# A change to a kernel

A Trainium2 kernel in Tile. Each change is traced through the code before it is run; then its result is given, and at the end why.

## The inputs

From the reference program:

~~~python
kernel_name = 'mk_adaln_attn_ffn_d1_seqx_r4_d3fd16'
~~~

The reference program's inputs, by name, type and shape:

~~~text
x: float32 [4, 512, 512]
fside_BxSxS_0: float32 [4, 512, 512]
cond_512: float32 [4, 128]
L0_cond_w: float32 [512]
L0_cond_u: float32 [512]
L0_attn_W_qkvz: float32 [12288, 512]
L0_attn_W_ba: float32 [64, 512]
L0_attn_conv_w: float32 [8192, 4]
L0_attn_dt_bias: float32 [32]
L0_attn_A_log: float32 [32]
L0_attn_norm_w: float32 [128]
L0_attn_W_out: float32 [512, 4096]
L0_cond2_w: float32 [512]
L0_cond2_u: float32 [512]
L0_ffn_weight: float32 [512, 512]
L0_ffn_bias: float32 [512]
~~~

## The kernel

This version passes the check below. Parts that the changes do not touch are left out, as marked.

~~~python
from contextlib import ExitStack
import concourse.bass as bass
import concourse.tile as tile
from concourse import mybir
from concourse.masks import make_identity
from concourse._compat import with_exitstack
F32 = mybir.dt.float32
I32 = mybir.dt.int32
AF = mybir.ActivationFunctionType
ALU = mybir.AluOpType
AX = mybir.AxisListType
PSUM = bass.MemoryType.PSUM
P = 128
EPS = 1e-6
BS = 32
GROUP = 4
AHEAD = 6
def bc(ap, axis, n):
    ap = ap.unsqueeze(axis)
    shape = list(ap.shape)
    shape[axis] = n
    return ap.to_broadcast(shape)
def backwards(ap):
    (ps, pn), (fs, fn) = ap.ap
    return bass.AP(ap.tensor, ap.offset + fs * (fn - 1), [[ps, pn], [-fs, fn]])
# ... lines 26 to 46 left out
):
    nc = tc.nc
    B, S, D = x.shape
    HV = A_log.shape[0]
    HQ = HV // 2
    HD = norm_w.shape[0]
    KT = D // P
    NC = S // P
    SLAB = 6 * HD
    NT = B * S
    class InOrder:
        def __init__(self, engine):
            self.engine = engine
        def __getattr__(self, name):
            op = getattr(self.engine, name)
            return lambda *args, **kw: tc.keep_in_program_order(op(*args, **kw))
    V, A, G, T, Q = (InOrder(e) for e in (nc.vector, nc.scalar, nc.gpsimd, nc.tensor, nc.sync))
    NB = P // BS
    NM = 2 * NC
    NU = B * HQ
    const = ctx.enter_context(tc.tile_pool(name="const", bufs=1))
    dram = ctx.enter_context(tc.tile_pool(name="dram", bufs=1, space=bass.MemoryType.DRAM))
    pp = ctx.enter_context(tc.tile_pool(name="pp", bufs=1, space=PSUM))
    banks = {"pp": 2, "pj": 3, "inv": 1, "st": 2}
    def bank(tag, name):
        return pp.tile([P, 512], F32, tag=tag, name=name, bufs=banks[tag])
    ident = const.tile([P, P], F32, name="ident")
    make_identity(nc, ident)
    ones = const.tile([P, P], F32, name="ones")
    G.memset(ones, 1.0)
    tri_le = const.tile([P, P], F32, name="tri_le")
# ... lines 78 to 82 left out
    tri_gt = const.tile([P, P], F32, name="tri_gt")
# ... lines 84 to 88 left out
    FAR = 1e30
    inv_t, inv_n = [], []
    for i in range(2):
        t = const.tile([P, NM, P], F32, name=f"inv_t{i}")
        G.memset(t, 0.0)
        inv_t.append(t)
        t = const.tile([2 * BS, NM, 3 * BS], F32, name=f"inv_n{i}")
        G.memset(t, 0.0)
        inv_n.append(t)
    wu = const.tile([P, 4, KT], F32, name="wu")
    for n, v in enumerate((w1, w2, u1, u2)):
        Q.dma_start(out=wu[:, n, :], in_=v.rearrange("(n p) -> p n", p=P))
    alog = const.tile([P, HV], F32, name="alog")
    Q.dma_start(out=alog, in_=A_log.partition_broadcast(P))
    dtb = const.tile([P, HV], F32, name="dtb")
    Q.dma_start(out=dtb, in_=dt_bias.partition_broadcast(P))
    nw = const.tile([P, 1], F32, name="nw")
    Q.dma_start(out=nw, in_=norm_w.rearrange("(p o) -> p o", o=1))
    base2 = dram.tile([B, KT, P, S], F32, name="base2")
    x1 = dram.tile([B, P, NC, D], F32, name="x1")
    wsc = dram.tile([HQ, SLAB // P, P, KT * P], F32, name="wsc")
    wosc = dram.tile([HQ, 2, P, D], F32, name="wosc")
    NG = (NU + GROUP - 1) // GROUP
    gsc = dram.tile([B, HQ, NC * 2 * P], F32, name="gsc")
    blocks_m = dram.tile([NG, GROUP, NB, NM, BS, BS], F32, name="blocks_m")
    blocks_n = dram.tile([NG, GROUP, NB, NM, BS, BS], F32, name="blocks_n")
    blocks_t = dram.tile([NG, GROUP, NB, NM, BS, BS], F32, name="blocks_t")
    with ExitStack() as main:
        bp = main.enter_context(tc.tile_pool(name="bp", bufs=2))
        wkp = main.enter_context(tc.tile_pool(name="wk", bufs=1))
        ld = main.enter_context(tc.tile_pool(name="ld", bufs=4))
        wp = main.enter_context(tc.tile_pool(name="wp", bufs=1))
        kp = main.enter_context(tc.tile_pool(name="kp", bufs=AHEAD + 2))
        mp = main.enter_context(tc.tile_pool(name="mp", bufs=AHEAD + 1))
        sp = main.enter_context(tc.tile_pool(name="sp", bufs=1))
        u1p = main.enter_context(tc.tile_pool(name="u1", bufs=1))
        u2p = main.enter_context(tc.tile_pool(name="u2", bufs=2))
        sm = main.enter_context(tc.tile_pool(name="sm", bufs=4))
        xs, cT, beta, gsum, eg = {}, {}, {}, {}, {}
        units = {}
        def unit(n):
            return (*divmod(n, HQ), units.setdefault(n, {}))
        first_raw = {}
        xs[0] = bp.tile([P, NC, D], F32, tag="x", name="x_0")
        for cb in range(KT):
            at = slice(cb * P, (cb + 1) * P)
            raw = ld.tile([P, NC, P], F32, tag="raw", name=f"raw_k_first_{cb}")
            for t, src in ((raw, fside), (xs[0][:, :, at], x)):
                A.dma_start(out=t, in_=src[0, :, at].rearrange("(c p) d -> p c d", p=P))
            first_raw[cb] = raw
        tf = const.tile([P, B], F32, name="tf")
        with tc.tile_pool(name="tcond", bufs=1) as tp:
            tcond = tp.tile([P, B, cond.shape[1]], F32, name="tcond")
# ... lines 142 to 146 left out
        half_tf = const.tile([P, B], F32, name="half_tf")
        V.tensor_scalar(half_tf, tf, 0.5, 0.5, ALU.mult, ALU.add)
        scale = const.tile([P, B], F32, name="scale")
        V.tensor_scalar(scale, tf, 0.2, 0.8, ALU.mult, ALU.add)
        ew = const.tile([P, 2, KT], F32, name="ew")
        A.activation(ew, wu[:, 0:2, :], AF.Exp)
        A.activation(ew, ew, AF.Exp, scale=-1.0)
        decay = const.tile([P, 2, KT, B], F32, name="decay")
        for n in range(2):
            V.tensor_tensor(decay[:, n], bc(ew[:, n, :], 2, B), bc(half_tf, 1, KT), ALU.mult)
        nea = const.tile([P, HV], F32, name="nea")
        A.activation(nea, alog, AF.Exp)
        V.tensor_scalar_mul(nea, nea, -1.0)
        def load_slice(w):
            b, d = w["b"], slice(w["cb"] * P, (w["cb"] + 1) * P)
            raw = w["raw"] = ld.tile([P, NC, P], F32, tag="raw", name=f"raw_{w['name']}")
            Q.dma_start(out=raw, in_=fside[b, :, d].rearrange("(c p) d -> p c d", p=P))
            if w["n"] == 0 and w["cb"] == 0:
                xs[b] = bp.tile([P, NC, D], F32, tag="x", name=f"x_{b}")
                Q.dma_start(out=xs[b], in_=x[b].rearrange("(c p) d -> p c d", p=P))
        def turn_slice(w, what):
            if what == "x" and w["n"]:
                return
            d = slice(w["cb"] * P, (w["cb"] + 1) * P)
            ps = w["ps_" + what] = bank("pj", f"ps_{what}_{w['name']}")
            for c in range(NC):
                raw = w["raw"][:, c, :] if what == "k" else xs[w["b"]][:, c, d]
                T.transpose(ps[:, c * P : (c + 1) * P], raw, ident)
        def wkv_start(n, b, cb, homes=None):
            w = {"n": n, "b": b, "cb": cb, "name": f"{n}_{b}_{cb}"}
            def tile_of(what):
                pool, tag = (homes or {}).get(what, (wkp, what))
                return pool.tile([P, S], F32, tag=tag, name=f"{what}_{w['name']}")
            w["tile"] = tile_of
            if n == 0 and cb == 0:
                cT[b] = bp.tile([P, KT, S], F32, tag="cT", name=f"cT_{b}")
            return w
        def wkv_copy(w):
            w["k"] = w["tile"]("k")
            A.copy(w["k"], w["ps_k"])
        def wkv_bound(w):
            n, cb, k = w["n"], w["cb"], w["k"]
            w["ek"] = w["tile"]("ek")
            V.tensor_scalar_min(w["ek"], k, 30.0)
            w["d"] = w["tile"]("d")
            V.tensor_scalar(w["d"], k, wu[:, 2 + n, cb : cb + 1], 30.0, ALU.add, ALU.min)
        def wkv_exp(w):
            A.activation(w["ek"], w["ek"], AF.Exp)
            A.activation(w["d"], w["d"], AF.Exp)
        def wkv_x(w):
            if w["n"] == 0:
                b, cb = w["b"], w["cb"]
                A.activation(cT[b][:, cb], w["ps_x"], AF.Exp, scale=-1.0)
        def wkv_mix(w):
            w["ekv"] = w["tile"]("ekv")
            G.tensor_tensor(w["ekv"], w["ek"], w["k"], ALU.mult)
            G.tensor_tensor(w["d"], w["d"], w["ek"], ALU.subtract)
        def wkv_scan(w, what, back):
            n, b, cb = w["n"], w["b"], w["cb"]
            dec = decay[:, n, cb, b : b + 1].to_broadcast([P, S])
            src = w["ek" if what == "d" else "ekv"]
            tag = "b" if back else {"d": "f", "n": "ek"}[what]
            t = w["tile"](tag)
            if back:
                V.tensor_tensor_scan(
                    backwards(t[:, :]), dec, backwards(src[:, :]), 0.0, ALU.mult, ALU.add
                )
            else:
                V.tensor_tensor_scan(t, dec, src, 0.0, ALU.mult, ALU.add)
            w[what + ("b" if back else "f")] = t
        def wkv_sum(w, what):
            f = w[what + "f"]
            G.tensor_tensor(f, f, w[what + "b"], ALU.add)
            if what == "n":
                G.tensor_tensor(w["d"], w["d"], w["k"], ALU.mult)
            G.tensor_tensor(f, f, w["d"], ALU.add)
        def wkv_under(w):
            den = w["df"]
            V.tensor_scalar_max(den, den, 1e-8)
            if w["n"] == 0:
                e = cT[w["b"]][:, w["cb"]]
                V.scalar_tensor_tensor(den, e, 1.0, den, ALU.add, ALU.mult)
        def wkv_over(w):
            V.reciprocal(w["df"], w["df"])
        def wkv_end(w):
            n, b, cb, num = w["n"], w["b"], w["cb"], w["nf"]
            dst = cT[b][:, cb] if n == 0 else num
            V.scalar_tensor_tensor(dst, num, scale[:, b : b + 1], w["df"], ALU.mult, ALU.mult)
            if n == 1:
                Q.dma_start(out=base2[b, cb], in_=num)
        def gates_product(g):
            b = g["b"]
            ps = bank("pj", f"ps_ba_{b}")
            ba = ps[:, : NC * 2 * HV].rearrange("p (c o) -> p c o", c=NC)
            for c in range(NC):
                for k in range(KT):
                    T.matmul(
                        ba[:, c, :], lhsT=cT[b][:, k, c * P : (c + 1) * P],
                        rhs=wbaT[:, k, :], start=(k == 0), stop=(k == KT - 1),
                    )
            g["ba"] = ps[:, : NC * 2 * HV].rearrange("p (c q f r) -> p c q f r", c=NC, f=2, r=2)
        def gates_tile(g, name, tag):
            t = wkp.tile([P, S], F32, tag=tag, name=f"sp_{name}_{g['b']}")
            return t[:, : NC * HV].rearrange("p (c h) -> p c h", c=NC)
        def gates_exp(g):
            b, ba = g["b"], g["ba"]
            beta[b] = bt = bp.tile([P, NC, HV], F32, tag="beta", name=f"beta_{b}")
# ... lines 254 to 281 left out
        def gates_sum(g):
            n = NC * HV
            ps = g["ps"] = bank("pj", f"ps_g_{g['b']}")
            flat = g["y"].rearrange("p c h -> p (c h)")
            for i, lhsT in enumerate((tri_le, tri_gt, ones)):
                T.matmul(ps[:, i * n : (i + 1) * n], lhsT=lhsT, rhs=flat, start=True, stop=True)
        def gates_keep(g):
            b, n, ps = g["b"], NC * HV, g["ps"]
            eg[b] = bp.tile([P, 3, NC, HV], F32, tag="eg", name=f"eg_{b}")
            A.activation(eg[b].rearrange("p a c h -> p (a c h)"), ps[:, : 3 * n], AF.Exp)
            gsum[b] = bp.tile([P, 2, NC, HV], F32, tag="gsum", name=f"gsum_{b}")
# ... lines 293 to 295 left out
            g["flat"] = wkp.tile([P, S], F32, tag="ekv", name=f"sp_f_{b}")
# ... lines 297 to 300 left out
        def gates_turn(g):
            g["pt"] = bank("pj", f"ps_gt_{g['b']}")
            T.transpose(g["pt"][: NC * HV, :P], g["flat"][:, : NC * HV], ident)
        def gates_rows(g):
            b, n = g["b"], NC * HV
            rows = wkp.tile([P, S], F32, tag="d", name=f"sp_r_{b}")
            A.copy(rows[:n, :P], g["pt"][:n, :P])
            Q.dma_start(out=gsc[b].rearrange("q (x t) -> (q x) t", t=P), in_=rows[:n, :P])
        def slab_start(n, r, home=None):
            b, hq, u = unit(n)
            tag, bufs = {0: ("wx", 3), 1: ("wk", 1), 2: ("wx", 3), 3: ("wx", 3)}.get(r, ("wz", 1))
            if home is not None:
                w = home.rearrange("p (k o) -> p k o", k=KT)
            elif r == 5:
                w = u["w4"]
            else:
                w = wp.tile([P, KT, (2 if r == 4 else 1) * P], F32, tag=tag, bufs=bufs, name=f"w_{n}_{r}")
            u[f"w{r}"] = w
            part = u[f"wpart{r}"] = w[:, :, P:] if r == 5 else w[:, :, :P]
            if b:
                Q.dma_start(out=part, in_=wsc[hq, r].rearrange("p (k o) -> p k o", k=KT))
                return
            raw = u[f"wraw{r}"] = ld.tile([P, D], F32, tag="raw", name=f"wraw_{n}_{r}")
            row = hq * SLAB + r * P
            Q.dma_start(out=raw, in_=W_qkvz[row : row + P, :])
        def slab_turn(n, r):
            b, hq, u = unit(n)
            if b == 0:
                ps = u[f"wps{r}"] = bank("pj", f"ps_w_{n}_{r}")
                for k in range(KT):
                    T.transpose(
                        ps[:, k * P : (k + 1) * P], u[f"wraw{r}"][:, k * P : (k + 1) * P], ident
                    )
        def slab_end(n, r):
            b, hq, u = unit(n)
            if b == 0:
                part = u[f"wpart{r}"]
                A.copy(part, u[f"wps{r}"].rearrange("p (k o) -> p k o", k=KT))
                if B > 1:
                    Q.dma_start(out=wsc[hq, r].rearrange("p (k o) -> p k o", k=KT), in_=part)
        def out_start(n, h):
            b, hq, u = unit(n)
            w = u[f"wo{h}"] = wp.tile([P, D], F32, tag="wo", bufs=2, name=f"wo_{n}_{h}")
            if b:
                Q.dma_start(out=w, in_=wosc[hq, h])
                return
            raw = u[f"woraw{h}"] = ld.tile([P, KT, P], F32, tag="raw", name=f"woraw_{n}_{h}")
            f = (2 * hq + h) * HD
            Q.dma_start(out=raw, in_=W_out[:, f : f + HD].rearrange("(n p) f -> p n f", p=P))
        def out_turn(n, h):
            b, hq, u = unit(n)
            if b == 0:
                ps = u[f"wops{h}"] = bank("pj", f"ps_wo_{n}_{h}")
                for k in range(KT):
                    T.transpose(ps[:, k * P : (k + 1) * P], u[f"woraw{h}"][:, k, :], ident)
        def out_end(n, h):
            b, hq, u = unit(n)
            if b == 0:
                A.activation(u[f"wo{h}"], u[f"wops{h}"], AF.Copy, scale=nw)
                if B > 1:
                    Q.dma_start(out=wosc[hq, h], in_=u[f"wo{h}"])
        def project(n, r, half):
            b, hq, u = unit(n)
            if half == 0:
                u[f"pp{r}"] = bank("pp", f"ps_p_{n}_{r}")
            for k in (2 * half, 2 * half + 1):
                T.matmul(
                    u[f"pp{r}"], lhsT=u[f"w{r}"][:, k, :], rhs=cT[b][:, k, :], start=(k == 0),
                    stop=(k == KT - 1),
                )
        def tap(n, r, back):
# ... lines 372 to 374 left out
            if back == 0:
                u[f"y{r}"] = y = u2p.tile([P, S], F32, tag="y", name=f"y_{n}_{r}")
# ... lines 377 to 383 left out
        def taps(n, r):
            for back in (1, 2, 3):
                tap(n, r, back)
        def silu(n, r):
            b, hq, u = unit(n)
            pool, tag = {0: (u2p, "q"), 1: (kp, "k"), 2: (u1p, "v"), 3: (u1p, "v")}[r]
            u[f"x{r}"] = pool.tile([P, S], F32, tag=tag, name=f"{tag}_{n}_{r}")
            A.activation(u[f"x{r}"], u[f"y{r}"], AF.Silu)
        def square(n, r):
            b, hq, u = unit(n)
            sq = u[f"sq{r}"] = u2p.tile([P, S], F32, tag="y", name=f"sq_{n}_{r}")
            A.activation(sq, u[f"x{r}"], AF.Square)
        def norms(n, r):
            b, hq, u = unit(n)
            ps = u[f"psn{r}"] = bank("pj", f"psn_{n}_{r}")
            for c in range(NC):
                T.matmul(
                    ps[c * 32 : (c + 1) * 32, :P], lhsT=ones[:, :32],
                    rhs=u[f"sq{r}"][:, c * P : (c + 1) * P], start=True, stop=True,
                )
        def norms_copy(n, r):
            b, hq, u = unit(n)
            t = u[f"sn{r}"] = sm.tile([P, P], F32, tag="sn", bufs=2, name=f"sn_{n}_{r}")
            A.copy(t, u[f"psn{r}"][:, :P])
        def norms_turn(n, r):
            b, hq, u = unit(n)
            ps = bank("pj", f"pss_{n}_{r}")
            T.transpose(ps[:, :P], u[f"sn{r}"], ident)
            u[f"pss{r}"] = ps[:, : P : P // NC]
        def root_start(v, n, name):
            y = sm.tile([P, n], F32, tag=f"rs_y{n}", name=f"rs_y_{name}")
            t = sm.tile([P, n], F32, tag=f"rs_t{n}", name=f"rs_t_{name}")
            V.tensor_single_scalar(t.bitcast(I32), v.bitcast(I32), 1, ALU.logical_shift_right)
            V.tensor_scalar(
                y.bitcast(I32), t.bitcast(I32), -1.0, float(0x5F3759DF), ALU.mult, ALU.add
            )
            return v, y, t
        def root(v, y, t):
            for _ in range(3):
                G.tensor_tensor(t, y, y, ALU.mult)
                G.tensor_tensor(t, t, v, ALU.mult)
                G.tensor_scalar(t, t, -0.5, 1.5, ALU.mult, ALU.add)
                G.tensor_tensor(y, y, t, ALU.mult)
        def gap_load(n, what):
            b, hq, u = unit(n)
            pool, tag = {"d": (mp, "M"), "t": (u2p, "at")}[what]
            dk = u[what] = pool.tile([P, NM, P], F32, tag=tag, name=f"dk{what}_{n}")
            Q.dma_start(
                out=dk.rearrange("p m t -> p (m t)"), in_=gsc[b, hq].partition_broadcast(P)
            )
        def gap_mask(n, what):
            dk = units[n][what]
            sign = 1 if what == "d" else -1
            G.affine_select(
                out=dk, in_=dk, compare_op=ALU.is_gt if sign > 0 else ALU.is_ge, fill=sign * FAR,
                base=0, pattern=[[0, NM], [-sign, P]], channel_multiplier=sign,
            )
        def gap_exp(n, what, part):
            b, hq, u = unit(n)
            dk = u[what]
            sign = 0 if what == "d" else 1
            for m in range(part * NM // 2, (part + 1) * NM // 2):
                A.activation(
                    dk[:, m, :], dk[:, m, :], AF.Exp, scale=2.0 * sign - 1.0,
                    bias=gsum[b][:, sign, m // 2, 2 * hq + m % 2 : 2 * hq + m % 2 + 1],
                )
        def key_norm(n):
            b, hq, u = unit(n)
            kn = sm.tile([P, NC], F32, tag="kn", name=f"kn_{n}")
            V.tensor_scalar_add(kn, u["pss1"], HD * EPS)
            u["kroot"] = root_start(kn, NC, f"k_{n}")
            u["rk"] = u["kroot"][1]
        def key_root(n):
            root(*units[n]["kroot"])
            key_factors(n)
        def key_factors(n):
            b, hq, u = unit(n)
            hs = slice(2 * hq, 2 * hq + 2)
            rk = u["rk"]
            br = u["br"] = kp.tile([P, NC, 2], F32, tag="br", name=f"br_{n}")
            G.tensor_tensor(br, beta[b][:, :, hs], bc(rk, 2, 2), ALU.mult)
            nbr = u["nbr"] = kp.tile([P, NC, 2], F32, tag="nbr", name=f"nbr_{n}")
            G.tensor_tensor(nbr, br, bc(rk, 2, 2), ALU.mult)
            G.tensor_scalar(nbr, nbr, -1.0, None, ALU.mult)
            nbe = u["nbe"] = kp.tile([P, NC, 2], F32, tag="nbe", name=f"nbe_{n}")
            G.tensor_tensor(nbe, nbr, eg[b][:, 0, :, hs], ALU.mult)
        def key_pairs(n):
            b, hq, u = unit(n)
            ps = u["kk"] = bank("inv", f"ps_kk_{n}").rearrange("p (c t) -> p c t", t=P)
            for c in range(NC):
                k = u["x1"][:, c * P : (c + 1) * P]
                T.matmul(ps[:, c], lhsT=k, rhs=k, start=True, stop=True)
        def key_matrix(n, part):
            b, hq, u = unit(n)
            M = u["d"]
            for c in (2 * part, 2 * part + 1):
                for h in range(2):
                    m = 2 * c + h
                    V.scalar_tensor_tensor(
                        M[:, m, :], u["kk"][:, c, :], u["nbr"][:, c, h : h + 1], M[:, m, :],
                        ALU.mult, ALU.mult,
                    )
        def key_blocks(n):
            M = units[n]["d"]
            g, i = divmod(n, GROUP)
            for d in range(NB):
                at = slice(d * BS, (d + 1) * BS)
                Q.dma_start(
                    out=blocks_m[g, i, d].rearrange("m i j -> i m j"), in_=M[at, :, at]
                )
        ROWS = "u d m i j -> (u d m) (i j)"
        group = {}
        def group_size(g):
            return min(GROUP, NU - g * GROUP) * NB * NM
        def group_load(g):
            size = group_size(g)
            L = group[g] = sp.tile([P, BS, BS], F32, tag="L", name=f"L_{g}")
            Q.dma_start(
                out=L[:size].rearrange("p i j -> p (i j)"), in_=blocks_m[g].rearrange(ROWS)[:size]
            )
        def group_step(g, j, E=G):
            size, L = group_size(g), group[g]
            left = BS - 1 - j
            t = sp.tile([P, BS * BS // 4], F32, tag="t", name=f"t_{g}_{j}")
            t = t[:, : left * j].rearrange("p (i j) -> p i j", j=j)
            E.tensor_tensor(
                t[:size], bc(L[:size, j + 1 :, j], 2, j), bc(L[:size, j, :j], 1, left), ALU.mult
            )
            E.tensor_tensor(L[:size, j + 1 :, :j], L[:size, j + 1 :, :j], t[:size], ALU.add)
            if j == BS - 2:
                E.memset(L.rearrange("p i j -> p (i j)")[:size, :: BS + 1], 1.0)
        def group_end(g):
            size, L = group_size(g), group.pop(g)
            Lt = sp.tile([P, BS, BS], F32, tag="Lt", name=f"Lt_{g}")
            A.copy(Lt[:size], L[:size].rearrange("p i j -> p j i"))
            for there, t in ((blocks_n, L), (blocks_t, Lt)):
                Q.dma_start(
                    out=there[g].rearrange(ROWS)[:size],
                    in_=t[:size].rearrange("p i j -> p (i j)"),
                )
        b0, b1, b2, b3 = (slice(d * BS, (d + 1) * BS) for d in range(NB))
        lo, hi = slice(0, 2 * BS), slice(2 * BS, 4 * BS)
        def inverse_load(n):
            b, hq, u = unit(n)
            Tt, Tn = u["Tt"], u["Tn"] = inv_t[n % 2], inv_n[n % 2]
            g, i = divmod(n, GROUP)
            for d, at in enumerate((b0, b1, b2, b3)):
                Q.dma_start(
                    out=Tt[at, :, at], in_=blocks_t[g, i, d].rearrange("m i j -> i m j")
                )
                if d < 3:
                    Q.dma_start(
                        out=Tn[b1 if d else b0, :, at],
                        in_=blocks_n[g, i, d].rearrange("m i j -> i m j"),
                    )
        def by_matrix(name):
            return bank("inv", name).rearrange("p (m t) -> p m t", m=NM)
        def inverse_1(n):
            b, hq, u = unit(n)
            M, Tt = u["d"], u["Tt"]
            ps = u["i"] = by_matrix(f"ps_i_{n}")
            for m in range(NM):
                for to, up, dn in ((b0, b0, b1), (b1, b2, b3)):
                    T.matmul(
                        ps[to, m, :BS], lhsT=M[dn, m, up], rhs=Tt[dn, m, dn], start=True, stop=True
                    )
        def inverse_1_end(n):
            b, hq, u = unit(n)
            u["nv"] = u1p.tile([2 * BS, NM, BS], F32, tag="nv", name=f"nv_{n}")
            V.tensor_copy(u["nv"], u["i"][lo, :, :BS])
        def inverse_2(n):
            b, hq, u = unit(n)
            Tn, nv = u["Tn"], u["nv"]
            ps = u["i"] = by_matrix(f"ps_j_{n}")
            for m in range(NM):
                for to, at, col in ((b0, b0, b0), (b2, b1, b2)):
                    T.matmul(
                        ps[to, m, :BS], lhsT=Tn[at, m, col], rhs=nv[at, m, :], start=True, stop=True
                    )
                T.matmul(
                    ps[b1, m, :BS], lhsT=nv[b0, m, :], rhs=Tn[b0, m, b0], start=True, stop=True
                )
        def inverse_2_end(n):
            b, hq, u = unit(n)
            Tt, Tn, ps = u["Tt"], u["Tn"], u["i"]
            V.tensor_copy(Tt[b2, :, b3], ps[b2, :, :BS])
            V.tensor_copy(Tn[b1, :, b0], ps[b1, :, :BS])
            V.tensor_copy(Tt[b0, :, b1], ps[b0, :, :BS])
        def inverse_3(n):
            b, hq, u = unit(n)
            ps = u["i"] = by_matrix(f"ps_i4_{n}")
            for m in range(NM):
                T.matmul(
                    ps[lo, m, :], lhsT=u["d"][hi, m, lo], rhs=u["Tt"][hi, m, hi],
                    start=True, stop=True,
                )
        def inverse_3_end(n):
            b, hq, u = unit(n)
            u["nw"] = u1p.tile([2 * BS, NM, 2 * BS], F32, tag="nw", name=f"nw_{n}")
            V.tensor_copy(u["nw"], u["i"][lo])
        def inverse_4(n):
            b, hq, u = unit(n)
            ps = u["i"] = by_matrix(f"ps_j4_{n}")
            for m in range(NM):
                T.matmul(
                    ps[lo, m, :], lhsT=u["Tn"][:, m, lo], rhs=u["nw"][:, m, :], start=True, stop=True
                )
        def inverse_4_end(n):
            b, hq, u = unit(n)
            V.tensor_copy(u["Tt"][lo, :, hi], u["i"][lo])
        def turn(n, r):
            b, hq, u = unit(n)
            ps = u[f"turn{r}"] = bank("pj", f"ps_{'kt' if r == 1 else 'v'}_{n}_{r}")
            for c in range(NC):
                tok = slice(c * P, (c + 1) * P)
                T.transpose(ps[:, tok], u[f"x{r}"][:, tok], ident)
        def turn_end(n, r):
            b, hq, u = unit(n)
            ps = u[f"turn{r}"]
            if r == 1:
                kt = u["kt"] = u1p.tile([P, NC, P], F32, tag="kt", name=f"kt_{n}")
                A.copy(kt.rearrange("p c d -> p (c d)"), ps)
                return
            if r == 2:
                u["vb"] = u2p.tile([P, NC, 2, HD], F32, tag="vb", name=f"vb_{n}")
# ... lines 609 to 613 left out
        def queries(n):
            b, hq, u = unit(n)
            ps = u["kq"] = bank("inv", f"ps_kq_{n}").rearrange("p (c t) -> p c t", t=P)
            for c in range(NC):
                tok = slice(c * P, (c + 1) * P)
                T.matmul(ps[:, c], lhsT=u["x1"][:, tok], rhs=u["x0"][:, tok], start=True, stop=True)
        def queries_end(n, part):
            b, hq, u = unit(n)
            two = u["t"][:, 4 * part : 4 * part + 4].rearrange("p (c h) t -> p c h t", c=2)
            V.tensor_tensor(two, bc(u["kq"][:, 2 * part : 2 * part + 2], 2, 2), two, ALU.mult)
        def query_norm(n):
            b, hq, u = unit(n)
            u["qe"] = sm.tile([P, NC], F32, tag="qe", name=f"qe_{n}")
            V.tensor_scalar(
                u["qe"], u["pss0"], HD * EPS, float(HD) * HD * EPS * EPS, ALU.mult, ALU.add
            )
        def z_product(n, j, half):
            b, hq, u = unit(n)
            if half == 0:
                u[f"z{j}"] = bank("pp", f"ps_z_{n}_{j}")
            c = 2 * j + half
            for k in range(KT):
                T.matmul(
                    u[f"z{j}"][:, half * 2 * HD : (half + 1) * 2 * HD],
                    lhsT=cT[b][:, k, c * P : (c + 1) * P], rhs=u["w4"][:, k, :],
                    start=(k == 0), stop=(k == KT - 1),
                )
        def z_silu(n, j):
            b, hq, u = unit(n)
            if j == 0:
                u["nz"] = u1p.tile([P, NC, 2, HD], F32, tag="nz", name=f"nz_{n}")
            A.activation(
                u["nz"][:, 2 * j : 2 * j + 2].rearrange("p c h d -> p (c h d)"), u[f"z{j}"], AF.Silu
            )
        def factor(n, what, c, h):
            b, hq, _ = unit(n)
            return eg[b][:, what, c, 2 * hq + h : 2 * hq + h + 1]
        def chunk_r(n, c):
            b, hq, u = unit(n)
            tok = slice(c * P, (c + 1) * P)
            ps = u["s"] = bank("st", f"ps_s_{n}_{c}").rearrange("p (n h d) -> p n h d", n=2, h=2)
            for i in (1, 0):
                T.matmul(ps[:, i], lhsT=u[f"x{i}"][:, tok], rhs=u["state"], start=True, stop=True)
        def chunk_r_end(n, c):
            b, hq, u = unit(n)
            u["r"] = u1p.tile([P, 2, HD], F32, tag="r", name=f"r_{n}_{c}")
            for h in range(2):
                V.scalar_tensor_tensor(
                    u["r"][:, h, :], u["s"][:, 1, h, :], u["nbe"][:, c, h : h + 1],
                    u["vb"][:, c, h, :], ALU.mult, ALU.add,
                )
        def chunk_q_end(n, c):
            b, hq, u = unit(n)
            u["qs"] = u1p.tile([P, 2, HD], F32, tag="qs", name=f"qs_{n}_{c}")
            for h in range(2):
                A.activation(
                    u["qs"][:, h, :], u["s"][:, 0, h, :], AF.Copy, scale=factor(n, 0, c, h)
                )
        def chunk_w(n, c):
            b, hq, u = unit(n)
            r = u["r"] if c else u["vb"][:, 0]
            u["pw"] = bank("st", f"ps_w_{n}_{c}").rearrange("p (n d) -> p n d", n=4)
            for h in range(2):
                T.matmul(
                    u["pw"][:, h, :], lhsT=u["Tt"][:, 2 * c + h, :], rhs=r[:, h, :],
                    start=True, stop=True,
                )
        def chunk_w_end(n, c):
            b, hq, u = unit(n)
            if c < NC - 1:
                u["wd"] = u2p.tile([P, 2, HD], F32, tag="wd", name=f"wd_{n}_{c}")
                for h in range(2):
                    A.activation(
                        u["wd"][:, h, :], u["pw"][:, h, :], AF.Copy, scale=factor(n, 1, c, h)
                    )
            u["w"] = u2p.tile([P, 2, HD], F32, tag="w", name=f"w_{n}_{c}")
            A.copy(u["w"], u["pw"][:, 0:2, :])
        def chunk_t(n, c):
            b, hq, u = unit(n)
            if c < NC - 1:
                u["pst"] = bank("st", f"ps_st_{n}_{c}").rearrange("p (n d) -> p n d", n=4)
                T.matmul(
                    u["pst"][:, 0:2, :], lhsT=u["kt"][:, c, :], rhs=u["wd"], start=True, stop=True
                )
            u["po"] = bank("st", f"ps_o_{n}_{c}").rearrange("p (n d) -> p n d", n=4)
            for h in range(2):
                T.matmul(
                    u["po"][:, h, :], lhsT=u["t"][:, 2 * c + h, :], rhs=u["w"][:, h, :],
                    start=True, stop=True,
                )
        def chunk_t_end(n, c):
            b, hq, u = unit(n)
            if c == 0:
                u["o"] = u2p.tile([P, NC, 2, HD], F32, tag="o", name=f"o_{n}")
                u["ms"] = sm.tile([P, NC, 2], F32, tag="ms", name=f"ms_{n}")
            if c < NC - 1:
                new = u2p.tile([P, 2, HD], F32, tag="state", name=f"state_{n}_{c}")
                if c:
                    for h in range(2):
# ... lines 713 to 715 left out
                        )
                else:
                    V.tensor_copy(new, u["pst"][:, 0:2, :])
                u["state"] = new
            if c:
                V.tensor_tensor(u["o"][:, c], u["po"][:, 0:2, :], u["qs"], ALU.add)
            else:
                V.tensor_copy(u["o"][:, c], u["po"][:, 0:2, :])
        def chunk_squares(n, c):
            b, hq, u = unit(n)
            for h in range(2):
                junk = u1p.tile([P, HD], F32, tag="junk", name=f"junk_{n}_{c}_{h}")
                A.activation(
                    junk, u["o"][:, c, h, :], AF.Square, accum_out=u["ms"][:, c, h : h + 1]
                )
        def out_norm(n):
            b, hq, u = unit(n)
            V.scalar_tensor_tensor(u["ms"], u["ms"], 1.0 / HD, bc(u["qe"], 2, 2), ALU.mult, ALU.add)
            u["oroot"] = root_start(u["ms"].rearrange("p c h -> p (c h)"), 2 * NC, f"o_{n}")
        def out_root(n):
            root(*units[n]["oroot"])
        def out_scale(n, h):
            b, hq, u = unit(n)
            f = u["oroot"][1]
            for c in range(NC):
                o = u["o"][:, c, h, :]
                V.scalar_tensor_tensor(
                    o, o, f[:, 2 * c + h : 2 * c + h + 1], u["nz"][:, c, h, :], ALU.mult, ALU.mult
                )
        def head_turn(n, h):
            b, hq, u = unit(n)
            ps = u["ps_h"] = bank("pj", f"ps_h_{n}_{h}")
            for c in range(NC):
                T.transpose(ps[:, c * P : (c + 1) * P], u["o"][:, c, h, :], ident)
        def head_end(n, h):
            b, hq, u = unit(n)
            if h == 0:
                u["hT"] = u1p.tile([P, 2, S], F32, tag="hT", name=f"hT_{n}")
            A.copy(u["hT"][:, h, :], u["ps_h"])
        def out_product(n, c):
            b, hq, u = unit(n)
            ps = u[f"out{c}"] = bank("pj", f"ps_out_{n}_{c}")
            for h in range(2):
                T.matmul(
                    ps, lhsT=u["hT"][:, h, c * P : (c + 1) * P], rhs=u[f"wo{h}"],
                    start=(h == 0), stop=(h == 1),
                )
        def out_add(n, c):
            b, hq, u = unit(n)
            V.tensor_tensor(xs[b][:, c], xs[b][:, c], u[f"out{c}"], ALU.add)
            if c == NC - 1:
                if hq == HQ - 1 and b < B - 1:
                    Q.dma_start(out=x1[b], in_=xs.pop(b))
                del units[n]
        last = {}
        def last_tile(what, shape, home):
            pool, tag = home
            last[what] = pool.tile(shape, F32, tag=tag, name=f"last_{what}")
        def last_start():
            last_tile("bias", [P, D], (kp, "k"))
            Q.dma_start(out=last["bias"], in_=ffn_b.partition_broadcast(P))
            last_tile("w", [P, KT, D], (bp, "cT"))
            last_tile("x", [P, NC, D], (bp, "x"))
        def fw_load(n):
            w = last["fw", n] = ld.tile([P, D], F32, tag="raw", name=f"fw_{n}")
            Q.dma_start(out=w, in_=ffn_w[n * P : (n + 1) * P, :])
        def fw_abs(n):
            ab = last["fa", n] = ld.tile([P, D], F32, tag="raw", name=f"fa_{n}")
            al = last["al", n] = sm.tile([P, 1], F32, tag="al", name=f"al_{n}")
            A.activation(ab, last["fw", n], AF.Abs, accum_out=al)
        def fw_sign(n):
            ab, al, w = last["fa", n], last["al", n], last["fw", n]
            V.tensor_scalar_mul(al, al, 1.0 / D)
            V.tensor_scalar(ab, w, 0.0, 2.0, ALU.is_ge, ALU.mult)
            V.tensor_scalar(ab, ab, -1.0, al, ALU.add, ALU.mult)
            V.tensor_tensor(ab, ab, w, ALU.subtract)
            V.tensor_tensor(ab, ab, w, ALU.add)
        def fw_turn(n):
            ps = last["fps", n] = bank("pj", f"ps_fw_{n}")
            for k in range(KT):
                T.transpose(ps[:, k * P : (k + 1) * P], last["fa", n][:, k * P : (k + 1) * P], ident)
        def fw_end(n):
            A.copy(
                last["w"][:, :, n * P : (n + 1) * P],
                last["fps", n].rearrange("p (k o) -> p k o", k=KT),
            )
        def last_base(b, half, fresh):
            if fresh:
                last_tile(f"c{half}", [P, 2, KT, P], (mp, "M"))
            for i in range(2):
                c = 2 * half + i
                Q.dma_start(
                    out=last[f"c{half}"][:, i],
                    in_=base2[b, :, :, c * P : (c + 1) * P].rearrange("k p t -> p k t"),
                )
        def last_load(b, c):
            Q.dma_start(out=last["x"][:, c], in_=x1[b, :, c])
        def last_x(b, c):
            return (xs[b] if b in xs else last["x"])[:, c]
        def last_turn(b, c):
            ps = last["ps", b, c] = bank("pj", f"ps_lx_{b}_{c}")
            for k in range(KT):
                T.transpose(
                    ps[:, k * P : (k + 1) * P], last_x(b, c)[:, k * P : (k + 1) * P], ident
                )
        def last_sigmoid(b, c):
            t = last["sg", b, c] = ld.tile([P, S], F32, tag="raw", name=f"sg_{b}_{c}")
            A.activation(t, last["ps", b, c], AF.Sigmoid)
        def last_mix(b, c):
            base = last[f"c{c // 2}"][:, c % 2].rearrange("p k t -> p (k t)")
            G.tensor_tensor(base, base, last["sg", b, c], ALU.mult)
            G.tensor_tensor(last_x(b, c), last_x(b, c), last["bias"], ALU.add)
        def last_product(b, c):
            ps = last["ps", b, c] = bank("pj", f"ps_f_{b}_{c}")
            for k in range(KT):
                T.matmul(
                    ps, lhsT=last[f"c{c // 2}"][:, c % 2, k, :], rhs=last["w"][:, k, :],
                    start=(k == 0), stop=(k == KT - 1),
                )
        def last_add(b, c):
            y = last_x(b, c)
            V.tensor_tensor(y, y, last["ps", b, c], ALU.add)
            Q.dma_start(out=out[b, c * P : (c + 1) * P, :], in_=y)
        K, F, C, O, W = AHEAD, 0, -1, -2, -3
        plan = [
# ... lines 841 to 859 left out
            [(chunk_t, C, 1), (inverse_3, F), ("gate", gates_turn), (chunk_t_end, C, 1), (head_end, O, 1), (silu, K, 1),
             ("wkv", wkv_scan, "d", False), (slab_start, F, 0), ("sub", 7, 27)],
            [(project, F, 2, 1), (slab_turn, F, 3), ("gate", gates_rows), (inverse_3_end, F), ("wkv", wkv_scan, "d", True),
             (square, K, 1), (chunk_squares, C, 1), ("sub", 8, 28)],
            [(chunk_r, C, 2), (inverse_4, F), (norms, K, 1), (tap, F, 2, 0), (slab_end, F, 3), (tap, F, 2, 1),
# ... lines 865 to 868 left out
            [(chunk_w, C, 2), (project, F, 3, 1), (chunk_w_end, C, 2), (key_norm, K), (key_root, K),
             (slab_end, F, 0), ("wkv", wkv_scan, "n", True), ("sub", 11, None)],
            [(project, F, 0, 0), (turn, F, 2), (tap, F, 3, 0), (taps, F, 3), ("store",), ("wkv", wkv_sum, "n"), (out_start, O, 0), ("sub", 12, None)],
            [(chunk_t, C, 2), (slab_turn, C, 4), (chunk_t_end, C, 2), (silu, F, 3),
# ... lines 873 to 888 left out
        INVERSE = (
# ... lines 890 to 892 left out
        EXTRA = {
            3: (0, 0), 4: (0, 1), 5: (0, 2), 7: (0, 3), 9: (1, 0), 11: (1, 1), 12: (1, 2), 13: (1, 3),
        }
        GATES = 8
        lent = []
        for pool, tag, count, shape in (
            (mp, "M", AHEAD + 1, [P, NM, P]), (u2p, "at", 2, [P, NM, P]),
            (u2p, "o", 2, [P, NC, 2, HD]), (u2p, "vb", 2, [P, NC, 2, HD]),
        ):
            for i in range(count):
                t = pool.tile(shape, F32, tag=tag, name=f"lent_{tag}_{i}")
                flat = t.rearrange("p m t -> p (m t)" if len(shape) == 3 else "p c h d -> p (c h d)")
                lent += [flat[:, :S], flat[:, S : 2 * S]]
        for tag in ("f", "b"):
            lent.append(wkp.tile([P, S], F32, tag=tag, name=f"lent_{tag}"))
        lent.reverse()
        homes = []
        for pool, tag, shape in ((u1p, "nz", [P, NC, 2, HD]), (u1p, "hT", [P, 2, S])):
            t = pool.tile(shape, F32, tag=tag, name=f"lent_{tag}")
            flat = t.rearrange("p a s -> p (a s)" if len(shape) == 3 else "p c h d -> p (c h d)")
            homes += [flat[:, :S], flat[:, S : 2 * S]]
        for i in range(2):
            homes.append(u2p.tile([P, S], F32, tag="q", name=f"lent_q_{i}"))
        def first_turn(w):
            cb, at = w["cb"], slice(w["cb"] * P, (w["cb"] + 1) * P)
            for what, tag in (("k", "pj"), ("x", "pp")):
                ps = w["ps_" + what] = bank(tag, f"ps_{what}_first_{w['cb']}")
                for c in range(NC):
                    T.transpose(
                        ps[:, c * P : (c + 1) * P],
                        first_raw[cb][:, c] if what == "k" else xs[0][:, c, at], ident,
                    )
        def first_bound(w):
            cb, ps = w["cb"], w["ps_k"]
            for what in ("k", "ek", "d", "ekv", "df", "db", "nb"):
                w[what] = lent.pop()
            w["nf"] = w["ek"]
            V.tensor_scalar_min(w["ek"], ps, 30.0)
            V.tensor_scalar(w["d"], ps, wu[:, 2, cb : cb + 1], 30.0, ALU.add, ALU.min)
            A.copy(w["k"], ps)
        def first_scan(w, what):
            dec = decay[:, 0, w["cb"], 0:1].to_broadcast([P, S])
            src = w["ek" if what == "d" else "ekv"]
            V.tensor_tensor_scan(w[what + "f"], dec, src, 0.0, ALU.mult, ALU.add)
            V.tensor_tensor_scan(
                backwards(w[what + "b"]), dec, backwards(src), 0.0, ALU.mult, ALU.add
            )
        def first_mix(w):
            G.tensor_tensor(w["ekv"], w["ek"], w["k"], ALU.mult)
            G.tensor_tensor(w["d"], w["d"], w["ek"], ALU.subtract)
            G.tensor_tensor(w["k"], w["d"], w["k"], ALU.mult)
        def first_sum(w, what):
            ps = w["sum_" + what] = bank("st", f"ps_{what}_first_{w['cb']}")
            parts = (w["d" if what == "d" else "k"], w[what + "f"], w[what + "b"])
            for i, part in enumerate(parts):
                T.matmul(ps, lhsT=ident, rhs=part, start=(i == 0), stop=(i == 2))
        def first_end(w):
            cb, den = w["cb"], w["df"]
            V.tensor_scalar_max(den, w["sum_d"], 1e-8)
            e = cT[0][:, cb]
            V.scalar_tensor_tensor(den, e, 1.0, den, ALU.add, ALU.mult)
            V.reciprocal(den, den)
            V.scalar_tensor_tensor(e, w["sum_n"], scale[:, 0:1], den, ALU.mult, ALU.mult)
# ... lines 956 to 960 left out
        for cb in range(KT):
            w = wkv_start(0, 0, cb)
            for i, f in enumerate(stages):
                work.append((i + 4 * cb, cb, f, w))
        turned = 0
        for i, (_, cb, f, w) in enumerate(sorted(work, key=lambda s: s[:2])):
            f, *args = f if isinstance(f, tuple) else (f,)
            f(w, *args)
            if i % 6 == 5 and turned < AHEAD:
# ... lines 970 to 981 left out
        wba_raw = ld.tile([2 * HV, D], F32, tag="raw", name="wba_raw")
        Q.dma_start(out=wba_raw, in_=W_ba)
        wbaT = wp.tile([P, KT, 2 * HV], F32, name="wbaT")
        ps = bank("pj", "ps_wba")
# ... lines 986 to 991 left out
        cw = wp.tile([P, 4 * HQ, 4], F32, name="cw")
        Q.dma_start(out=cw, in_=conv_w.rearrange("(n p) k -> p n k", p=P))
        g = {"b": 0}
        def first_key(n):
            project(n, 1, 0)
            project(n, 1, 1)
        def first_conv(n):
            tap(n, 1, 0)
            taps(n, 1)
        kn = kp.tile([P, AHEAD * NC], F32, tag="kn", bufs=1, name="kn_first")
        def first_norm(n):
            silu(n, 1)
            square(n, 1)
            norms(n, 1)
            norms_copy(n, 1)
            norms_turn(n, 1)
            V.tensor_scalar_add(kn[:, n * NC : (n + 1) * NC], units[n]["pss1"], HD * EPS)
# ... lines 1009 to 1046 left out
        def extra(i):
            b, hq = divmod(i, HQ)
            if i not in extras and hq in EXTRA and i < NU:
                n, cb = EXTRA[hq]
                if b + (n == 0) < B:
                    extras[i] = wkv_start(n, b + (n == 0), cb)
            return extras.get(i)
        jobs = {}
        def job(i, slot, f, *args):
            jobs.setdefault((i, slot), []).append((f, args))
        at = NU - AHEAD
        job(at, 0, last_start)
        for n in range(KT):
            i, slot = at + n // 2, 9 * (n % 2)
            job(i - (slot == 0), (slot - 4) % 22, fw_load, n)
            for more, f in ((0, fw_abs), (1, fw_sign), (3, fw_turn), (4, fw_end)):
                job(i, slot + more, f, n)
        for b in range(B - 1):
            i = at + 2 + 2 * b
            for half in range(2):
                job(i - 1, 15 + half, last_base, b, half, b == 0)
# ... lines 1068 to 1076 left out
        def last_step():
            n = NU - 1
            for f, *cs in (
                (out_product, 0), (out_product, 1), (out_add, 0), (out_product, 2), (out_add, 1),
                (last_turn, 0), (last_sigmoid, 0), (out_product, 3), (out_add, 2), (last_turn, 1),
                (last_mix, 0), (last_sigmoid, 1), (last_turn, 2), (out_add, 3), (last_mix, 1),
                (last_sigmoid, 2), (last_product, 0), (last_mix, 2), (last_turn, 3),
                (last_sigmoid, 3), (last_mix, 3), (last_product, 1), (last_add, 0),
                (last_product, 2), (last_add, 1), (last_product, 3), (last_add, 2), (last_add, 3),
            ):
                f(n if f in (out_product, out_add) else B - 1, *cs)
        for i in range(NU - W - 1):
            b, hq = divmod(i, HQ)
# ... lines 1090 to 1131 left out
_INS = [
# ... lines 1133 to 1136 left out
_OUTS = [((4, 512, 512), "float32")]
def kernel(**inputs):
# ... lines 1139 to 1145 left out
    for name in _INS:
        a = _np.ascontiguousarray(inputs[name])
        arrays[f"in_{name}_dram"] = a
        args.append(nc.dram_tensor(f"in_{name}_dram", a.shape, _mybir.dt.from_np(a.dtype), kind="ExternalInput").ap())
    for i, (shape, dtype) in enumerate(_OUTS):
        dt = _mybir.dt.from_np(_np.dtype(dtype))
        args.append(nc.dram_tensor(f"out_{i}_dram", shape, dt, kind="ExternalOutput").ap())
# ... lines 1153 to 1158 left out
~~~

## The check

Each version is built for the chip and then run in the instruction-level simulator with its race detector on. The run must end, and the outputs must be finite and agree with the reference within bounds. A version can fail by a data race, a semaphore race, a deadlock, NaN or inf, wrong values, a read of memory that it has not written, or a refusal by the build. The simulator fills memory that was never written with NaN and refuses most reads of bytes that still belong to an earlier tile. Tile gives a tile its slot at its first write; tiles of one tag take their slots in the order in which the code first writes them, while other ready work may be reordered; a deadlock over slots is found when the kernel is built. The race detector takes semaphore waits and drains, with what follows from them, as order. Queue order serves between TensorE's matmuls and transposes, except in the row-tile case below; on another engine it does not order a compute instruction's write after an earlier compute instruction's read, whatever the distance. It also counts as data races, when nothing orders them, two engines on one PSUM bank and 32-partition quadrant, reads included; two matmuls from different row tiles of one tiling mode into one bank and quadrant; and two Pool instructions in which different Q7 cores both read or both write the same 16 partitions, the cores being counted from each operand's start partition. A wait on an engine's compute instruction covers its earlier compute instructions. Most reads of SBUF or PSUM bytes last written under another tensor's name are refused, padding included.

## Change 1, to the kernel above

~~~diff
--- before.py
+++ after.py
@@ -92,7 +92,7 @@
         t = const.tile([P, NM, P], F32, name=f"inv_t{i}")
         G.memset(t, 0.0)
         inv_t.append(t)
-        t = const.tile([2 * BS, NM, 3 * BS], F32, name=f"inv_n{i}")
+        t = const.tile([P, NM // 2, 3 * BS], F32, name=f"inv_n{i}")
         G.memset(t, 0.0)
         inv_n.append(t)
     wu = const.tile([P, 4, KT], F32, name="wu")
@@ -521,76 +521,88 @@
                     out=there[g].rearrange(ROWS)[:size],
                     in_=t[:size].rearrange("p i j -> p (i j)"),
                 )
-        b0, b1, b2, b3 = (slice(d * BS, (d + 1) * BS) for d in range(NB))
-        lo, hi = slice(0, 2 * BS), slice(2 * BS, 4 * BS)
+        blocks = [slice(d * BS, (d + 1) * BS) for d in range(NB)]
+        b0, b1, b2, b3 = blocks
+        halves = lo, hi = slice(0, 2 * BS), slice(2 * BS, 4 * BS)
+        HM = NM // 2
+        in_turn = [(h * HM + m, h, m) for m in range(HM) for h in range(2)]
         def inverse_load(n):
             b, hq, u = unit(n)
             Tt, Tn = u["Tt"], u["Tn"] = inv_t[n % 2], inv_n[n % 2]
             g, i = divmod(n, GROUP)
-            for d, at in enumerate((b0, b1, b2, b3)):
+            for d, at in enumerate(blocks):
                 Q.dma_start(
                     out=Tt[at, :, at], in_=blocks_t[g, i, d].rearrange("m i j -> i m j")
                 )
                 if d < 3:
-                    Q.dma_start(
-                        out=Tn[b1 if d else b0, :, at],
-                        in_=blocks_n[g, i, d].rearrange("m i j -> i m j"),
-                    )
+                    for h in range(2):
+                        Q.dma_start(
+                            out=Tn[blocks[2 * h + (d > 0)], :, at],
+                            in_=blocks_n[g, i, d, h * HM : (h + 1) * HM].rearrange("m i j -> i m j"),
+                        )
         def by_matrix(name):
             return bank("inv", name).rearrange("p (m t) -> p m t", m=NM)
         def inverse_1(n):
             b, hq, u = unit(n)
             M, Tt = u["d"], u["Tt"]
             ps = u["i"] = by_matrix(f"ps_i_{n}")
-            for m in range(NM):
-                for to, up, dn in ((b0, b0, b1), (b1, b2, b3)):
+            for m, h, mh in in_turn:
+                for up, dn, to in ((b0, b1, 2 * h), (b2, b3, 2 * h + 1)):
                     T.matmul(
-                        ps[to, m, :BS], lhsT=M[dn, m, up], rhs=Tt[dn, m, dn], start=True, stop=True
+                        ps[blocks[to], mh, :BS], lhsT=M[dn, m, up], rhs=Tt[dn, m, dn],
+                        start=True, stop=True,
                     )
         def inverse_1_end(n):
             b, hq, u = unit(n)
-            u["nv"] = u1p.tile([2 * BS, NM, BS], F32, tag="nv", name=f"nv_{n}")
-            V.tensor_copy(u["nv"], u["i"][lo, :, :BS])
+            u["nv"] = u1p.tile([P, HM, BS], F32, tag="nv", name=f"nv_{n}")
+            V.tensor_copy(u["nv"], u["i"][:, :HM, :BS])
         def inverse_2(n):
             b, hq, u = unit(n)
             Tn, nv = u["Tn"], u["nv"]
             ps = u["i"] = by_matrix(f"ps_j_{n}")
-            for m in range(NM):
-                for to, at, col in ((b0, b0, b0), (b2, b1, b2)):
-                    T.matmul(
-                        ps[to, m, :BS], lhsT=Tn[at, m, col], rhs=nv[at, m, :], start=True, stop=True
-                    )
-                T.matmul(
-                    ps[b1, m, :BS], lhsT=nv[b0, m, :], rhs=Tn[b0, m, b0], start=True, stop=True
-                )
+            for what in range(3):
+                for m, h, mh in in_turn:
+                    at, dn = blocks[2 * h], blocks[2 * h + 1]
+                    if what == 0:
+                        to, lhsT, rhs = b0, Tn[at, mh, b0], nv[at, mh, :]
+                    elif what == 1:
+                        to, lhsT, rhs = b2, Tn[dn, mh, b2], nv[dn, mh, :]
+                    else:
+                        to, lhsT, rhs = dn, nv[at, mh, :], Tn[at, mh, b0]
+                    T.matmul(ps[to, m, :BS], lhsT=lhsT, rhs=rhs, start=True, stop=True)
         def inverse_2_end(n):
             b, hq, u = unit(n)
             Tt, Tn, ps = u["Tt"], u["Tn"], u["i"]
             V.tensor_copy(Tt[b2, :, b3], ps[b2, :, :BS])
-            V.tensor_copy(Tn[b1, :, b0], ps[b1, :, :BS])
+            for h in range(2):
+                dn = blocks[2 * h + 1]
+                V.tensor_copy(Tn[dn, :, b0], ps[dn, h * HM : (h + 1) * HM, :BS])
             V.tensor_copy(Tt[b0, :, b1], ps[b0, :, :BS])
         def inverse_3(n):
             b, hq, u = unit(n)
             ps = u["i"] = by_matrix(f"ps_i4_{n}")
-            for m in range(NM):
+            for m, h, mh in in_turn:
                 T.matmul(
-                    ps[lo, m, :], lhsT=u["d"][hi, m, lo], rhs=u["Tt"][hi, m, hi],
+                    ps[halves[h], mh, :], lhsT=u["d"][hi, m, lo], rhs=u["Tt"][hi, m, hi],
                     start=True, stop=True,
                 )
         def inverse_3_end(n):
             b, hq, u = unit(n)
-            u["nw"] = u1p.tile([2 * BS, NM, 2 * BS], F32, tag="nw", name=f"nw_{n}")
-            V.tensor_copy(u["nw"], u["i"][lo])
+            u["nw"] = u1p.tile([P, HM, 2 * BS], F32, tag="nw", name=f"nw_{n}")
+            V.tensor_copy(u["nw"], u["i"][:, :HM])
         def inverse_4(n):
             b, hq, u = unit(n)
             ps = u["i"] = by_matrix(f"ps_j4_{n}")
-            for m in range(NM):
+            for m, h, mh in in_turn:
+                at = halves[h]
                 T.matmul(
-                    ps[lo, m, :], lhsT=u["Tn"][:, m, lo], rhs=u["nw"][:, m, :], start=True, stop=True
+                    ps[at, mh, :], lhsT=u["Tn"][at, mh, lo], rhs=u["nw"][at, mh, :],
+                    start=True, stop=True,
                 )
         def inverse_4_end(n):
             b, hq, u = unit(n)
-            V.tensor_copy(u["Tt"][lo, :, hi], u["i"][lo])
+            for h in range(2):
+                V.tensor_copy(u["Tt"][lo, h * HM : (h + 1) * HM, hi], u["i"][halves[h], :HM])
         def turn(n, r):
             b, hq, u = unit(n)
             ps = u[f"turn{r}"] = bank("pj", f"ps_{'kt' if r == 1 else 'v'}_{n}_{r}")
~~~

### Trace

1. The diff, hunk by hunk.
- Hunk 1: each `inv_n` tile goes from [64, 8, 96] to [128, 4, 96], with `NM = 2 * NC = 8`. Tag and pool stay, and the memset covers the new shape.
- Hunk 2, names: `blocks`, `halves`, `HM = 4`, and `in_turn` = (0,0,0), (4,1,0), (1,0,1), (5,1,1), ..., (3,0,3), (7,1,3), as (matrix, half, index in half).
- `inverse_load`: the `Tn` loads are split by half, six DMAs instead of three.
- `inverse_1`: output quadrant `2 * h` or `2 * h + 1`, column `mh`; `nv` becomes [128, 4, 32].
- `inverse_2`: three passes over `in_turn`, with operands from quadrants `2h` and `2h+1`; its end copies into `Tn` per half.
- `inverse_3` and `inverse_4`: output halves `lo`/`hi`; `nw` becomes [128, 4, 64]; the last copy is made per half.
- PSUM is still tag "inv", one bank, seen as [128, 8, 64] fp32, 2 KiB per partition.

2. Shapes and space. `inv_n` falls from 8*96*4 = 3072 to 1536 bytes a partition, `nv` from 1024 to 512, and `nw` from 2048 to 1024. Space only shrinks. `NT`, `NM` and `NB` are unaltered.

3. Does `inverse_load` put each block where it is later read? Before, d=0 went to rows b0, d=1 and d=2 to rows b1, for all 8 matrices. Now h=0, d=0 writes `Tn[b0, :, b0]` from matrices 0..3, and h=1, d=0 writes `Tn[b2, :, b0]` from matrices 4..7. For d=2, h=1, `blocks[3]` takes columns b2. The source is 4 matrices by 32 by 32, rearranged to [32, 4, 32], which equals the destination. Column block b1 of rows b0 and b2 stays at the zeros of `G.memset(t, 0.0)`, and `inverse_4` needs them zero. No byte of `Tn[:, :, lo]` is unwritten, since [b1/b3, :, b0] comes from `inverse_2_end`.

4. `inverse_1`, row tiles. First trip m=0, h=0: `M[b1, 0, b0]` and `Tt[b1, 0, b1]` into quadrant 0; then rows b3 into quadrant 1. Second trip m=4, h=1: rows b1 into quadrant 2, rows b3 into quadrant 3. Last trip m=7: the same with mh=3. Quadrants 0 and 2 see only row tile 32, and quadrants 1 and 3 only row tile 96. No bank and quadrant gets two row tiles here. `inverse_1_end` copies `u["i"][:, :HM, :BS]`, which is exactly 4 quadrants by 4 indices by 32 columns, all written.

5. `inverse_2`, values. For m=5, h=1, mh=1: pass 0 takes `Tn[b2, 1, b0]` and `nv[b2, 1]`, the first block pair of matrix 5, into `ps[b0, 5]`. Pass 1 takes rows b3 into `ps[b2, 5]`. Pass 2 takes `nv[b2, 1]` and `Tn[b2, 1, b0]` into `ps[b3, 5]`. In each matmul both operands start at the same partition. The end reads `ps[b3, 4:8]` for h=1 and `ps[b1, 0:4]` for h=0, the parts written. Arithmetically this agrees with the old code.

6. `inverse_2`, row tiles: does each output quadrant still get one row tile? Before, quadrant 0 came from rows b0 only, quadrant 2 from rows b1 only, quadrant 1 from rows b0 only. Now pass 0 is `to, lhsT, rhs = b0, Tn[at, mh, b0], nv[at, mh, :]` with `at = blocks[2 * h]`.
- Trip 1 (m=0, h=0): rows 0-31, row tile 0, into quadrant 0, columns 0-31 of the bank.
- Trip 2 (m=4, h=1): rows 64-95, row tile 64, into quadrant 0, columns 256-287 of the same bank.
- Trips 3 and 4 repeat this at m=1 and m=5, and the last pair at m=3 and m=7.
Both have K=32 and M=32, one tiling mode.

7. Could an order close it? The columns are disjoint, but the PSUM page of the Trainium skill says that two TensorE writes from different row tiles of one mode into one bank and quadrant raise the collision (at 4 or more fp32 columns; here there are 32). Both matmuls are on the TensorE queue. `keep_in_program_order` keeps their place in the program; it adds no printed wait on completion. Tile gives two TensorE instructions queue order only, which does not serve across row tiles. No other engine's instruction stands between trips 1 and 2, so no semaphore round trip orders them. The question stays open as a fault.

8. Pass 1 repeats it: `to, lhsT, rhs = b2, Tn[dn, mh, b2], nv[dn, mh, :]` has row tile 32 for h=0 and row tile 96 for h=1, both into quadrant 2. Pass 2 does not: quadrant 1 gets only row tile 0 and quadrant 3 only row tile 64.

9. `inverse_3`: `u["d"][hi, m, lo]` always comes from rows 64-127; outputs go to lo for matrices 0..3 and hi for 4..7. One row tile throughout. The full-bank read `u["i"][:, :HM]` covers 128 by 4 by 64, all written.

10. `inverse_4`: h=0 has rows 0-63 into partitions 0-63, h=1 rows 64-127 into 64-127. Each output half has its own row tile. `Tn[hi, mh, lo]` and `nw[hi, mh]` hold matrices 4..7. The end copies `u["i"][hi, :4]` into `Tt[lo, 4:8, hi]`, 64 partitions starting on quadrant boundaries, with one PSUM input and an SBUF output. Shapes agree at [64, 4, 64].

11. Does `start=True` clear something wanted? Every product is a single matmul, so no accumulation is open, and clearing bits leaves data alone. That closes without harm.

12. Weighing. Data layout, shapes and legality hold on the printed lines. The fault is pass 0 of `inverse_2`, whose first two matmuls already join row tiles 0 and 64 in quadrant 0 of the "inv" bank, with pass 1 repeating it for tiles 32 and 96. It does not depend on the schedule, since the two are adjacent in the TensorE order with nothing between. The values agree arithmetically, so the race detector should report first: a data race of the PSUM conflict kind is forecast.

Verdict before the run: it fails with a data race (chance of passing: 4 in 100).

### Result

The version failed with a data race.

~~~text
PsumBankConflict: PSUM bank conflict (core 0): PE WRITE(ps_j_0_1189) and the earlier PE WRITE(ps_j_0_1189) both use PSUM bank 7, partitions 0-31, and nothing orders them: the earlier instruction is PE instruction #260 and engine PE is only synchronized with PE instructions through #259. PSUM collision: two Tensor Engine matmuls from different row tiles (stationary operands at SBUF partitions 0 and 64, tiling mode 32x32) write the same PSUM bank quadrant (partitions 0-31 and 0-31) without ordering. The PE array runs different row tiles of one tiling mode concurrently; on trn2 this is NRT error 1004 (PSUM_COLLISION) at 4 or more fp32 columns per matmul and silently wrong sums at 1-2 columns.
Prior Instruction I-1190 :  PE Matmult wait:S[DVE_49]>=232 out=[dt.float32@ps_j_0_1189_set:[[512, 32], [1, 32]]] in=[dt.float32@nv_0_1187_set:[[128, 32], [1, 32]], dt.float32@inv_n0_78_set:[[384, 32], [1, 32]]] start_tensor_calc=True stop_tensor_calc=True tile_size=(32, 32) tile_position=(0, 0) 
Current Instruction I-1191 :  PE Matmult wait:S[DMAHW2_49]>=176 out=[dt.float32@ps_j_0_1189_set+256:[[512, 32], [1, 32]]] in=[dt.float32@nv_0_1187_set+8192:[[128, 32], [1, 32]], dt.float32@inv_n0_78_set+24576:[[384, 32], [1, 32]]] start_tensor_calc=True stop_tensor_calc=True tile_size=(32, 32) tile_position=(64, 0) 
~~~

## Trying a fix

Step 6 found it: instructions #260 and #261 (I-1190, I-1191), row tiles 0 and 64, share partitions 0-31 of bank 7 in `ps_j_0`. Step 8 adds tiles 32 and 96. A repair can give every output quadrant one row tile, pass 2 included, and keep the halves.

~~~diff
--- before.py
+++ after.py
@@ -565,18 +565,19 @@
                     at, dn = blocks[2 * h], blocks[2 * h + 1]
                     if what == 0:
-                        to, lhsT, rhs = b0, Tn[at, mh, b0], nv[at, mh, :]
+                        to, col, lhsT, rhs = at, mh, Tn[at, mh, b0], nv[at, mh, :]
                     elif what == 1:
-                        to, lhsT, rhs = b2, Tn[dn, mh, b2], nv[dn, mh, :]
+                        to, col, lhsT, rhs = dn, mh, Tn[dn, mh, b2], nv[dn, mh, :]
                     else:
-                        to, lhsT, rhs = dn, nv[at, mh, :], Tn[at, mh, b0]
-                    T.matmul(ps[to, m, :BS], lhsT=lhsT, rhs=rhs, start=True, stop=True)
+                        to, col, lhsT, rhs = at, HM + mh, nv[at, mh, :], Tn[at, mh, b0]
+                    T.matmul(ps[to, col, :BS], lhsT=lhsT, rhs=rhs, start=True, stop=True)
         def inverse_2_end(n):
             b, hq, u = unit(n)
             Tt, Tn, ps = u["Tt"], u["Tn"], u["i"]
-            V.tensor_copy(Tt[b2, :, b3], ps[b2, :, :BS])
             for h in range(2):
-                dn = blocks[2 * h + 1]
-                V.tensor_copy(Tn[dn, :, b0], ps[dn, h * HM : (h + 1) * HM, :BS])
-            V.tensor_copy(Tt[b0, :, b1], ps[b0, :, :BS])
+                at, dn = blocks[2 * h], blocks[2 * h + 1]
+                ms = slice(h * HM, (h + 1) * HM)
+                V.tensor_copy(Tt[b2, ms, b3], ps[dn, :HM, :BS])
+                V.tensor_copy(Tn[dn, :, b0], ps[at, HM:, :BS])
+                V.tensor_copy(Tt[b0, ms, b1], ps[at, :HM, :BS])
         def inverse_3(n):
             b, hq, u = unit(n)
~~~

Quadrants 0 to 3 now receive only row tiles 0, 32, 64 and 96. Passes 0 and 2 share `at` but use slots 0-3 and 4-7, so nothing is overwritten, and no space is added. The end makes six copies instead of four, all of written columns with matching [32, 4, 32] shapes. The remaining risk is the copies that move between quadrants, and the later `inverse_3` and `inverse_4`, which the failing run had not reached; both look sound. Chance of passing: 90 in 100.

The patched version passed the check.

The run confirms that the conflict is gone and that the six copies give right values; no chip ran it. The patch cures the fault: it adds no wait and keeps the split by halves. It gives up only two whole-width copies, each now made per half. One number in the try is unsupported: "#260 and #261". The message numbers only the earlier matmul, #260, and says PE is synchronised "through #259".

## Why change 1 failed

The PSUM page of the Trainium skill decides it: different row tiles of one tiling mode may not write one bank and quadrant unsynchronised, and disjoint columns do not help. It reports error 1004 at 4 or more columns on trn2, so these 32-column matmuls would be a fault on a chip too (not run). In the original kernel's `inverse_2`, quadrants 0 and 1 came only from b0 and quadrant 2 only from b1.

The trace in hindsight. Steps 6 and 8 hold and decide the case, and step 7's doubt about an order is settled by the report that nothing orders the pair.

One wording is off: step 9 calls `u["i"][:, :HM]` a full-bank read, but it covers all 128 partitions and only 4 of the 8 indices, 256 of the bank's 512 columns; its conclusion that all of this is written holds.

Step 8's second conflict was not reached in the failing run; by the code it is real, and the patched version lacks it, because `dn, mh` sends those outputs to quadrants 1 and 3. The data layout followed in steps 3, 9 and 10 also stands in the patched version, which passed.

To carry over. When matmul operands are spread over more SBUF partition quadrants, list for each output bank and quadrant the row tiles that write it: two different ones of one tiling mode without a synchronisation between them collide even at disjoint columns.
